# A change to a kernel

A Trainium2 kernel in raw Bass for eight cores. Each change is traced through the code before it is run; then its result is given, and at the end why.

## The inputs

From the reference program:

~~~python
kernel_name = 'mk_prb_d1_jaxref_2048_58958e'
def setup_inputs(seed: int = 0):
    np.random.seed(seed)
    _w = jnp.asarray
    def _L0_attn_setup():
        import jax, jax.numpy as jnp
        import numpy as np
        H = 64
        P = 64
        HID = 2048
        N = 128
        G_ = 1
        LC = 256
        K = 4
        INTER = 2 * HID
        CONV_DIM = INTER + 2 * G_ * N
        PROJ = INTER + CONV_DIM + H
        EPS = 1e-05
        def segment_sum(x):
            T = x.shape[-1]
            xe = jnp.broadcast_to(x[..., None], x.shape + (T,))
            mask_lo = jnp.tril(jnp.ones((T, T), dtype=bool), -1)
            xe = jnp.where(mask_lo, xe, 0.0)
            seg = jnp.cumsum(xe, axis=-2)
            mask = jnp.tril(jnp.ones((T, T), dtype=bool), 0)
            return jnp.where(mask, seg, -jnp.inf)
        key = jax.random.key(seed)
        ks = jax.random.split(key, 4)
        B, S = (4, 1024)
        return {'hidden_states': jax.random.normal(ks[0], (B, S, HID), jnp.float32), 'in_proj_w': jax.random.normal(ks[1], (HID, PROJ), jnp.float32) * 0.02, 'in_proj_b': jnp.zeros((PROJ,), jnp.float32), 'conv_w': jax.random.normal(ks[2], (CONV_DIM, K), jnp.float32) * 0.2, 'dt_bias': jnp.ones((H,), jnp.float32), 'A_log': jnp.log(jnp.arange(1, H + 1, dtype=jnp.float32)), 'D': jnp.ones((H,), jnp.float32), 'norm_weight': jnp.ones((INTER,), jnp.float32), 'out_proj_w': jax.random.normal(ks[3], (INTER, HID), jnp.float32) * 0.02, 'out_proj_b': jnp.zeros((HID,), jnp.float32)}
    _L0_attn_in = _L0_attn_setup()
    def _L0_ffn_setup():
        import jax, jax.numpy as jnp
        import numpy as np
        E, TOPK, H, I = (8, 2, 2048, 4096)
        SOFTCAP = 30.0
        key = jax.random.key(seed)
        ks = jax.random.split(key, 5)
        s = 1.0 / np.sqrt(H)
        si = 1.0 / np.sqrt(I)
        return {'hidden_states': jax.random.normal(ks[0], (4, 2048, H), jnp.float32), 'w_gate': jax.random.normal(ks[1], (H, E), jnp.float32) * s, 'w1': jax.random.normal(ks[2], (E, H, I), jnp.float32) * s, 'w3': jax.random.normal(ks[3], (E, H, I), jnp.float32) * s, 'w2': jax.random.normal(ks[4], (E, I, H), jnp.float32) * si}
    _L0_ffn_in = _L0_ffn_setup()
    _d = {
        "L0_attn_hidden_states": _L0_attn_in["hidden_states"],
        "L0_attn_in_proj_w": _L0_attn_in["in_proj_w"],
        "L0_attn_in_proj_b": _L0_attn_in["in_proj_b"],
        "L0_attn_conv_w": _L0_attn_in["conv_w"],
        "L0_attn_dt_bias": _L0_attn_in["dt_bias"],
        "L0_attn_A_log": _L0_attn_in["A_log"],
        "L0_attn_D": _L0_attn_in["D"],
        "L0_attn_norm_weight": _L0_attn_in["norm_weight"],
        "L0_attn_out_proj_w": _L0_attn_in["out_proj_w"],
        "L0_attn_out_proj_b": _L0_attn_in["out_proj_b"],
        "L0_ffn_w_gate": _L0_ffn_in["w_gate"],
        "L0_ffn_w1": _L0_ffn_in["w1"],
        "L0_ffn_w3": _L0_ffn_in["w3"],
        "L0_ffn_w2": _L0_ffn_in["w2"],
    }
    _x0 = _d["L0_attn_hidden_states"]
    _d["L0_attn_hidden_states"] = jax.random.normal(jax.random.fold_in(jax.random.key(seed), 1), (4, 2048, 2048), dtype=_x0.dtype)
    del _x0
    return _d
~~~

## The kernel

This version passes the check below. Parts that the changes do not touch are left out, as marked.

~~~python
import numpy as np
from collections import namedtuple
from contextlib import ExitStack
import concourse.bacc as bacc
import concourse.bass as bass
import concourse.mybir as mybir
from concourse.bass_utils import run_bass_kernel_spmd
F32 = mybir.dt.float32
BF16 = mybir.dt.bfloat16
I32 = mybir.dt.int32
ALU = mybir.AluOpType
AF = mybir.ActivationFunctionType
AX = mybir.AxisListType
D = 2048
TPC = 1024
H = 64
KCV = 4
INTER = 4096
CONV = 4352
NCT = 34
NK = 16
NFT = 32
EPS = 1e-5
NBT = [8, 8, 6, 4, 4, 3, 3, 2]
NSP = 3
HBT = [4, 4, 3]
NTILE = sum(NBT)
ORDER = [3, 4, 5, 6, 0, 1, 2, 7]
NSMALL = 4
EW = [128 * (HBT[r] if r < NSP else NBT[r]) for r in range(8)]
NPS = [2 if r < NSP else 1 for r in range(8)]
RING = 6
def before(r, count):
    return sum(count[q] for q in ORDER[:ORDER.index(r)])
def small(r):
    return ORDER.index(r) < NSMALL
TB0 = [before(r, NBT) for r in range(8)]
Job = namedtuple("Job", "kind main ft u0 nu q s")
XI = 24
def projection_jobs():
    jobs, u, q, s = [], 0, 0, 0
    def add(kind, main, ft, nu, conv, staged):
        nonlocal u, q, s
        jobs.append(Job(kind, main, ft, u, nu, q if conv else None, s if staged else None))
        u, q, s = u + nu, q + int(conv), s + int(staged)
# ... lines 46 to 48 left out
    for ft in range(NFT):
# ... lines 50 to 54 left out
    for ft in range(NFT):
        add("hs", 1, ft, 2, True, True)
    for ft in range(NFT):
        add("gate", 1, ft, 2, False, True)
    return jobs
JOBS = projection_jobs()
JH = [3 + ft if ft < XI else 6 + ft for ft in range(NFT)]
JDT, JB, JC = XI + 3, XI + 4, XI + 5
CONVS = [job for job in JOBS if job.q is not None]
WR = 6
N2, NPRE = 38, 42
SLOT_OF = {n: (n - NPRE + 1) * 176 // (len(JOBS) - NPRE) - 1 for n in range(NPRE, len(JOBS))}
JOB_AT = {slot: n for n, slot in SLOT_OF.items()}
class Own:
    def __init__(self, eng, sem):
        self.eng, self.sem, self.n = eng, sem, 0
    def mark(self, inst):
        inst.then_inc(self.sem, 1)
        self.n += 1
    def settle(self):
        self.eng.wait_ge(self.sem, self.n)
    def step(self, inst):
        self.mark(inst)
        self.settle()
def build_nc():
    nc = bacc.Bacc("TRN2", target_bir_lowering=False)
    es = ExitStack()
    def din(name, shape):
        return nc.dram_tensor(name, list(shape), F32, kind="ExternalInput").ap()
    def dint(name, shape, dtype):
        return nc.dram_tensor(name, list(shape), dtype, kind="Internal").ap()
# ... lines 86 to 112 left out
    o_out = nc.dram_tensor("o_out", [TPC, D], F32, kind="ExternalOutput").ap()
# ... lines 114 to 123 left out
    def sbt(name, shape, dtype=F32):
        return es.enter_context(nc.sbuf_tensor(name, list(shape), dtype)).ap()
    def sem(name):
        return es.enter_context(nc.semaphore(name))
    def sems(name, n):
        return [sem(f"{name}{i}") for i in range(n)]
    id128b = sbt("id128b", (128, 128), BF16)
# ... lines 131 to 139 left out
    prev3 = sbt("prev3", (128, NCT * 3))
    sb_ba = sbt("sb_ba", (128, NCT))
    w3ba = sbt("w3ba", (128, NCT))
    sb_bg = sbt("sb_bg", (128, NFT))
    sb_dexp = sbt("sb_dexp", (128, 32))
    sb_nw = sbt("sb_nw", (128, 32))
    sb_hm = sbt("sb_hm", (128, 1))
    sb_wg = sbt("sb_wg", (128, NK * 8), BF16)
    sb_badt = sbt("sb_badt", (64, 1))
    sb_dtb = sbt("sb_dtb", (64, 1))
    aneg = sbt("aneg", (64, 1))
    epsc = sbt("epsc", (128, 1))
    bnst = sbt("bnst", (128, 2 * 24))
# ... lines 153 to 164 left out
    MEM = 50688
    mem = es.enter_context(nc.sbuf_tensor("mem", [128, MEM], F32))
    def sf(o, n, parts=128):
        return mem.ap()[0:parts, o:o + n]
    def sb(o, n, parts=128):
        return mem.ap().bitcast(BF16)[0:parts, 2 * o:2 * o + n]
# ... lines 171 to 173 left out
    def kept(o):
        return Kept(sf(o, 512), sf(o + 512, 512), sf(o + 1024, 512),
                    [sb(o + 1536 + i * 512, TPC) for i in range(2)], sb(o + 2560, TPC),
                    sb(o + 3072, TPC), sf(o + 3584, 1024), sf(o + 4608, INTER))
    ebT, wT, decB, apart, bT, cm, gt, s0 = kept(16384)
    kept_p, kept_s = sf(16384, 8704), sf(15872, 8704)
    sk = kept(15872)
# ... lines 181 to 192 left out
    def w_buf(n):
        return wring[n % WR] if n < N2 else wring[(n - N2) % 2]
# ... lines 195 to 206 left out
    def xg_half(r, b):
        w = EW[r] * NPS[r]
        return sb((8192 if small(r) else 0) + b * 4 * w, 8 * w)
    def xg(r, k):
        w = EW[r] * NPS[r]
        return sb((8192 if small(r) else 0) + k * w // 2, w)
    def h_tile(r, it):
        w = EW[r] * NPS[r]
        return sb((12288 if small(r) else 8192) + it * w // 2, w)
    def yTb(r, b):
        return (yT_small if small(r) else yT_large)[b]
    def rowsb(r, b):
        return (rows_small if small(r) else rows_large)[b]
    def s1b(r, b):
        return (s1_small if small(r) else s1_large)[b]
    eb = [[sf((i * 2 + j) * 512, 512) for j in range(2)] for i in range(2)]
    hsg = [sb(2048, 4096), sb(12288, 4096)]
    sgg = [sb(4096, 4096), sb(6144, 4096)]
    sbf = [[sb(o + c * 256, 512) for c in range(8)] for o in (8192, 29696)]
    hsw = [sb(10240 + i * 256, 512) for i in range(4)]
    sst = [sf(11264 + i * 512, 512) for i in range(2)]
    stmp = sf(14336, 512)
    eax = [sf(14848 + i * 512, 512) for i in range(2)]
    hsT = [sb(24576 + i * 2048, 4096) for i in range(2)]
    mt = [sb(28672 + i * 256, 512) for i in range(2)]
    sq = [sb(29184 + i * 256, 512) for i in range(2)]
    y1 = [sf(31744 + i * 512, 512) for i in range(2)]
    yt = [sf(32768 + i * 512, 512) for i in range(2)]
    xgr = [sb(34304 + ft * 512, TPC) for ft in range(NFT)]
    woc = [sb(i * 8192, 16384) for i in range(2)]
    xr = [sf(16384 + i * 512, 512) for i in range(2)]
    ya = [sf(17408 + i * 512, 512) for i in range(2)]
    yb = [sf(18432 + i * 512, 512) for i in range(2)]
    ob = [sf(19456 + i * 512, 512) for i in range(2)]
    bo_s = sf(20480, D)
    psb = [es.enter_context(nc.psum_tensor(f"psb{i}", [128, 512], F32)) for i in range(8)]
    def psf(i, n=512, p=128):
        return psb[i].ap()[0:p, 0:n]
    def psh(i, n=1024, p=128):
        return psb[i].ap().bitcast(BF16)[0:p, 0:n]
    cs_ld, cg_ld, cs_ms, aneg_ex, cs_dv, tb_in = (sem(n) for n in (
# ... lines 248 to 258 left out
        sem(n) for n in ("sc_ac", "sc_df", "sc_ex", "sc_w", "tm_tr", "tm_ev", "bt_tr", "bt_ev",
                         "ht_tr", "tw_ev", "u0_mm", "s0_ev"))
    ap_rdy, ap_ld, g_mm, g_ev, dc_mm, dc_ev = (sem(n) for n in (
        "ap_rdy", "ap_ld", "g_mm", "g_ev", "dc_mm", "dc_ev"))
    sv_st, sv_ld = sem("sv_st"), sem("sv_ld")
    hg_ld, sg_ld = sems("hg_ld", 2), sems("sg_ld", 2)
    sa_mm, er_act, ea_act, mt_rdy, yd_mm, yo_mm, y1_rdy, yt_rdy, ys_rdy, xg_rdy = (
        sem(n) for n in ("sa_mm", "er_act", "ea_act", "mt_rdy", "yd_mm", "yo_mm", "y1_rdy",
                         "yt_rdy", "ys_rdy", "xg_rdy"))
    hx_tr, hx_ev, hw_rdy, us_mm, dk_rdy, ss_rdy, sb_rdy, sq_rdy, ss_mm = (sem(n) for n in (
        "hx_tr", "hx_ev", "hw_rdy", "us_mm", "dk_rdy", "ss_rdy", "sb_rdy", "sq_rdy", "ss_mm"))
    rs_act, rs_rdy, op_mm, op_ev, bo_ld = (sem(n) for n in (
        "rs_act", "rs_rdy", "op_mm", "op_ev", "bo_ld"))
    wo_ld, xr_ld, o_st = sems("wo_ld", 4), sems("xr_ld", 2), sems("o_st", 2)
    xz_rdy = sem("xz_rdy")
    fw_ld, xg_ld, sc_st = sems("fw_ld", RING), sems("xg_ld", 3), sems("sc_st", 2)
    ti_tr, ti_ev6, ti_ev7, fa_mm, fa_act, fa_ev, fb_mm, fb_ev, to_tr, to_ev = (
        sem(n) for n in ("ti_tr", "ti_ev6", "ti_ev7", "fa_mm", "fa_act", "fa_ev",
                         "fb_mm", "fb_ev", "to_tr", "to_ev"))
    dv_own, ac_own, gp_own = sem("dv_own"), sem("ac_own"), sem("gp_own")
    NCS = 12
    NTG = [(NBT[r] + 3) // 4 for r in range(8)]
# ... lines 281 to 283 left out
    TO_ALL, FB_ALL = 16 * sum(NTG), 16 * sum(NPS)
    NU = JOBS[-1].u0 + 2
    U2 = JOBS[N2].u0
    def pj_bank(u):
        return u % 3 if u < U2 else u % 2
    def pairs(r):
        return 2 if small(r) else 3
    def pair_bank(r, q):
        return 2 + 2 * (q % 2) if small(r) else 2 * (q % 3)
    def down_bank(r, q):
        return 2 + q % 4 if small(r) else q % 6
    def spills(s):
        return len([i for i in range(NFT, s + 1) if i % 3 == s % 3])
    def sync_program(sp_):
        def halo_load(i):
            sp_.dma_start(out=ln_x[i % 3], in_=x_halo[i * 128:(i + 1) * 128, :]
                          ).then_inc(ln_ld[i % 3], 16)
# ... lines 301 to 324 left out
        for i in range(3):
            for hh in range(2):
                sp_.dma_start(out=apart[hh][i * 32:(i + 1) * 32, :],
                              in_=a16[i][hh * 32:(hh + 1) * 32, :]).then_inc(ap_ld, 16)
        for job in JOBS:
            if job.s is None or not job.main:
# ... lines 331 to 349 left out
        sp_.wait_ge(fb_mm, FB0[7])
        sp_.wait_ge(ti_ev6, NTILE)
        sp_.wait_ge(ti_ev7, NTILE)
        sp_.dma_start(out=kept_s, in_=sv_d).then_inc(sv_ld, 16)
        for g in range(8):
            if g >= 2:
                sp_.wait_ge(xg_rdy, 8 * (g - 1))
            sp_.dma_start(out=hsg[g % 2].rearrange("p (f t) -> p f t", f=4),
                          in_=hs_d[4 * g:4 * g + 4, :, :].rearrange("f p t -> p f t")
                          ).then_inc(hg_ld[g % 2], 16)
            sp_.dma_start(out=sgg[g % 2].rearrange("p (f t) -> p f t", f=4),
                          in_=sg_d[4 * g:4 * g + 4, :, :].rearrange("f p t -> p f t")
                          ).then_inc(sg_ld[g % 2], 16)
        sp_.wait_ge(xg_rdy, 64)
        sp_.wait_ge(sc_st[0], 32 * NTILE)
        sp_.wait_ge(sc_st[1], 32 * NTILE)
        sp_.dma_start(out=bo_s, in_=bo_b).then_inc(bo_ld, 16)
        for n in range(34):
# ... lines 368 to 381 left out
    def gpsimd_program(gp):
# ... lines 383 to 399 left out
        for n in range(N2):
# ... lines 401 to 403 left out
            if n == N2 - 3:
                gp.wait_ge(tb_in, 16)
                gp.wait_ge(rt_rec, 1)
                for j in range(16):
                    gp.indirect_dma_start(
                        out=tab_d, out_offset=bass.IndirectOffsetOnAxis(ap=sidx[:, j:j + 1], axis=0),
                        in_=rec[:, j, :], in_offset=None).then_inc(tb_sc, 16)
        def ring_free(n):
            r, s = ORDER[n // 48], n % 48
            if s < 32:
                gp.wait_ge(fa_mm, FP0[r] + (s + 1) * NPS[r])
            else:
                gp.wait_ge(fb_mm, FB0[r] + (s - 31) * NPS[r])
# ... lines 417 to 432 left out
        def gather(r, t):
            n = TB0[r] + t
            if n >= 3:
                gp.wait_ge(ti_tr, 2 * (n - 2))
            gp.indirect_dma_start(
                out=xgs[n % 3], out_offset=None, in_=xn_d,
                in_offset=bass.IndirectOffsetOnAxis(ap=tokI[:, n:n + 1], axis=0),
                bounds_check=TPC - 1, oob_is_err=False).then_inc(xg_ld[n % 3], 16)
        def scatter(r, c):
            gp.wait_ge(to_ev, TO0[r] + 4 * (c + 1) * NTG[r])
            for t in range(NBT[r]):
                n = TB0[r] + t
                gp.indirect_dma_start(
                    out=y2_quart,
                    out_offset=bass.IndirectOffsetOnAxis(ap=destI[:, c * NTILE + n:c * NTILE + n + 1],
                                                         axis=0),
                    in_=rowsb(r, c % 2)[:, t * 512:(t + 1) * 512], in_offset=None,
                    bounds_check=8 * TPC - 1, oob_is_err=False).then_inc(sc_st[c % 2], 16)
        job_weights(38)
        gp.wait_ge(dc_ev, 1)
# ... lines 453 to 469 left out
        for i, r in enumerate(ORDER):
            for s in range(48):
# ... lines 472 to 483 left out
                if s == 47:
                    scatter(r, 1)
                if i >= 1 and s == 2:
                    scatter(ORDER[i - 1], 2)
                if i >= 1 and s == 5:
                    scatter(ORDER[i - 1], 3)
        scatter(7, 2)
        scatter(7, 3)
        def weigh(g, c):
            n = 7 * g + c
            gp.wait_ge(hx_ev, 4 * g + c // 2 + 1)
            if n >= 4:
                gp.wait_ge(us_mm, n - 3)
            gp.tensor_tensor(hsw[n % 4].rearrange("p (h d) -> p h d", h=8),
                             hsT[g % 2][:, c * 512:(c + 1) * 512].rearrange("p (h d) -> p h d", h=8),
                             sk.wT[:, c * 64 + g * 8:c * 64 + g * 8 + 8].unsqueeze(2).to_broadcast(
                                 [128, 8, 64]),
                             op=ALU.mult).then_inc(hw_rdy, 1)
        def decay(g, c):
            n = 7 * g + c
            if n >= 1:
                gp.wait_ge(ss_rdy, n)
            s_in = sk.s0[:, g * 512:(g + 1) * 512] if c == 0 else sst[c % 2]
            gp.tensor_tensor(stmp.rearrange("p (h d) -> p h d", h=8),
                             s_in.rearrange("p (h d) -> p h d", h=8),
                             sk.decB[:, c * 64 + g * 8:c * 64 + g * 8 + 8].unsqueeze(2).to_broadcast(
                                 [128, 8, 64]),
                             op=ALU.mult).then_inc(dk_rdy, 1)
        gp.wait_ge(sv_ld, 16)
        for c in range(7):
            weigh(0, c)
            if c < 6:
                decay(0, c)
        for u in range(64):
            g, k = u // 8, u % 8
            if k == 0:
                decay(g, 6)
            if g < 7:
                if k >= 2:
                    decay(g + 1, k - 2)
                if k % 2 == 1:
                    weigh(g + 1, k - 1)
                    if k < 7:
                        weigh(g + 1, k)
            gp.wait_ge(y1_rdy, u + 1)
            gp.wait_ge(yt_rdy, u + 1)
            gp.tensor_tensor(yt[u % 2], yt[u % 2], y1[u % 2], op=ALU.add).then_inc(ys_rdy, 1)
        gp.wait_ge(xg_rdy, 64)
        gp.wait_ge(ss_mm, 64)
        for dc in range(4):
            if dc >= 2:
                gp.wait_ge(op_mm, 8 * (dc - 1))
            for i in range(8):
                gp.dma_start(out=woc[dc % 2][:, i * 2048:(i + 1) * 2048], in_=wo_t[dc, i, :, :]
                             ).then_inc(wo_ld[(dc % 2) * 2 + i // 4], 16)
    def tensor_program(pe):
        pe.wait_ge(cg_ld, 80)
        pe.wait_ge(cs_ms, 1)
        def rows_norm(i):
            pe.wait_ge(ln_nrm, i + 1)
            src, bank = (ln_bf[i % 2], 3) if i < 8 else (ln_bfm, 6)
            for g in range(2):
                if i >= 1:
                    pe.wait_ge((ln_ev3, ln_ev4)[g], i)
                for j in range(8):
                    m = pe.transpose(psh(bank + g)[:, j * 128:(j + 1) * 128],
                                     src[:, (g * 8 + j) * 128:][:, 0:128], id128b)
                m.then_inc(ln_tr, 1)
        def router_scores():
            pe.wait_ge(ln_ev3, 16)
            pe.wait_ge(ln_ev4, 16)
            for t in range(8):
                for k in range(NK):
                    m = pe.matmul(psf(7)[:, t * 8:(t + 1) * 8],
                                  x0[k][:, t * 128:(t + 1) * 128],
                                  sb_wg[:, k * 8:(k + 1) * 8],
                                  start=(k == 0), stop=(k == NK - 1))
            m.then_inc(rt_mm, 1)
        def router_counts():
            pe.wait_ge(rt_mask, 1)
            pe.wait_ge(rt_th, 1)
            pe.matmul(psf(7)[:, 0:64], trib, rmaskb, start=True, stop=True)
            pe.matmul(psf(7)[:, 64:128], onesb, rmaskb, start=True, stop=True).then_inc(rt_cnt, 1)
        for i in range(8):
            rows_norm(i)
# ... lines 569 to 602 left out
        def halo_rows(ft):
            pe.wait_ge(st_rdy, ft + 1)
            if ft >= 2:
                pe.wait_ge(tw_ev, ft - 1)
            for i in range(8):
                m = pe.transpose(psh(3 + ft % 2)[:, i * 128:(i + 1) * 128],
                                 st[ft % 3][:, i * 128:(i + 1) * 128], id128b)
            m.then_inc(ht_tr, 1)
        def halo_state(g):
            pe.wait_ge(tw_ev, 4 * g + 4)
            if g >= 1:
                pe.wait_ge(s0_ev, g)
            for i in range(8):
                m = pe.matmul(psf(5), bTh[:, i * 128:(i + 1) * 128],
                              hswh[g % 2][:, i * 512:(i + 1) * 512],
                              start=(i == 0), stop=(i == 7))
            m.then_inc(u0_mm, 1)
# ... lines 620 to 631 left out
        for ft in range(2, NFT):
# ... lines 633 to 671 left out
            if ft == XI + 6:
                pe.wait_ge(g_ev, 2)
                pe.matmul(psf(6), onesf, dtv[:, 0:512], start=True, stop=True).then_inc(dc_mm, 1)
        project(38)
        halo_rows(30)
# ... lines 677 to 709 left out
        def rows_out(r, dt_i):
            pe.wait_ge(fb_ev, FB0[r] + (dt_i + 1) * NPS[r])
            for g in range(NTG[r]):
                n = TO0[r] + dt_i * NTG[r] + g
                if n >= 2:
                    pe.wait_ge(to_ev, n - 1)
                for t in range(g * 4, min(g * 4 + 4, NBT[r])):
                    m = pe.transpose(psf(6 + n % 2)[:, (t % 4) * 128:(t % 4 + 1) * 128],
                                     yTb(r, dt_i % 2)[:, t * 128:(t + 1) * 128], id128fs)
                m.then_inc(to_tr, 1)
# ... lines 720 to 770 left out
        def spread(u):
            g, hf, j = u // 8, (u % 8) // 4, u % 4
            if u >= 1:
                pe.wait_ge(er_act, 2 * u)
                pe.wait_ge(ea_act, u)
            h0 = 8 * g + 2 * j
            a_t = sk.apart[h0 // 32][:, hf * 512:(hf + 1) * 512]
            for hh in range(2):
                q = h0 % 32 + hh
                pe.matmul(psf(hh), selb[:, q:q + 1].to_broadcast([128, 128]), a_t,
                          start=True, stop=False)
                pe.matmul(psf(hh), id128b, maskb.unsqueeze(1).to_broadcast([128, 4, 128]),
                          start=False, stop=True).then_inc(sa_mm, 1)
            for hh in range(2):
                q = h0 % 32 + hh
                m = pe.matmul(psb[2].ap()[hh * 64:(hh + 1) * 64, :],
                              selb[:, q:q + 1].to_broadcast([128, 64]), a_t,
                              start=True, stop=True)
            m.then_inc(sa_mm, 1)
        def hs_rows(g, cc):
            n = 4 * g + cc
            pe.wait_ge(hg_ld[g % 2], 16 * (g // 2 + 1))
            if n >= 1:
                pe.wait_ge(hx_ev, n)
            for c in (2 * cc, 2 * cc + 1):
                for j in range(4):
                    m = pe.transpose(psh(5)[:, (c % 2) * 512 + j * 128:][:, 0:128],
                                     hsg[g % 2][:, j * 1024 + c * 128:][:, 0:128], id128b)
            m.then_inc(hx_tr, 1)
        def state_in(g, c):
            n = 7 * g + c
            pe.wait_ge(hw_rdy, n + 1)
            if n >= 1:
                pe.wait_ge(ss_rdy, n)
            pe.matmul(psf(6), sk.bT[:, c * 128:(c + 1) * 128], hsw[n % 4], start=True, stop=True
                      ).then_inc(us_mm, 1)
        def squares(u):
            hf = (u % 8) // 4
            pe.wait_ge(sq_rdy, u + 1)
            for c in range(4):
                m = pe.matmul(psf(7)[:, hf * 4 + c:hf * 4 + c + 1],
                              sq[u % 2][:, c * 128:(c + 1) * 128], onesb[:, 0:1],
                              start=(u == 0 and c == 0), stop=(u == 63 and c == 3))
            m.then_inc(ss_mm, 1)
        pe.wait_ge(fb_ev, FB_ALL)
        pe.wait_ge(to_ev, TO_ALL)
        pe.wait_ge(sv_ld, 16)
        spread(0)
        for cc in range(4):
            hs_rows(0, cc)
        for c in range(6):
            state_in(0, c)
        for u in range(64):
            g, k = u // 8, u % 8
            hf, j = k // 4, k % 4
            if u < 63:
                spread(u + 1)
            if k == 0:
                state_in(g, 6)
            if g < 7:
                if k % 2 == 0:
                    hs_rows(g + 1, k // 2)
                if k >= 2:
                    state_in(g + 1, k - 2)
            pe.wait_ge(sb_rdy, 8 * g + hf * 4 + 4)
            if u >= 1:
                pe.wait_ge(yt_rdy, u)
            for c4 in range(4):
                c = hf * 4 + c4
                m = pe.matmul(psf(4)[:, c4 * 128:(c4 + 1) * 128],
                              sbf[g % 2][c][:, j * 128:(j + 1) * 128],
                              sk.cm[:, c * 128:(c + 1) * 128], start=True, stop=True)
            m.then_inc(yo_mm, 1)
            if u >= 1:
                pe.wait_ge(y1_rdy, u)
            for hh in range(2):
                pe.wait_ge(mt_rdy, 2 * u + hh + 1)
                for c4 in range(4):
                    c = hf * 4 + c4
                    m = pe.matmul(psb[3].ap()[hh * 64:(hh + 1) * 64, c4 * 128:(c4 + 1) * 128],
                                  hsT[g % 2][:, c * 512 + j * 128 + hh * 64:][:, 0:64],
                                  mt[hh][:, c4 * 128:(c4 + 1) * 128], start=True, stop=True)
            m.then_inc(yd_mm, 1)
            if u >= 2:
                squares(u - 2)
        squares(62)
        squares(63)
        pe.wait_ge(y1_rdy, 64)
        for n in range(32):
            dc, t = n // 8, n % 8
            if n >= 4:
                pe.wait_ge(op_ev, n - 3)
            for ft in range(NFT):
                if t == 0 and ft % 16 == 0:
                    pe.wait_ge(wo_ld[(dc % 2) * 2 + ft // 16], 64 * (dc // 2 + 1))
                m = pe.matmul(psf(n % 4), xgr[ft][:, t * 128:(t + 1) * 128],
# ... lines 867 to 869 left out
    def scalar_program(ac):
        own = Own(ac, ac_own)
        def ln_root(i):
            ls = lnst[:, (i % 2) * 4:(i % 2) * 4 + 4]
            ac.wait_ge(ln_va, i + 1)
            ac.activation(ls[:, 2:3], ls[:, 1:2], AF.Sqrt, bias=epsc).then_inc(ln_sq, 1)
# ... lines 876 to 889 left out
        def ln_columns(t):
            xt = sb((8192 if t < 8 else 0) + 4096, 8 * TPC).rearrange("p (k c) -> p k c", k=8)
            ac.wait_ge(ln_tr, 2 * t + 2)
            ac.activation(xt[:, :, (t % 8) * 128:(t % 8 + 1) * 128],
                          psh(4 if t < 8 else 7).rearrange("p (k c) -> p k c", k=8), AF.Identity
                          ).then_inc(ln_ev4, 1)
# ... lines 896 to 904 left out
        def softplus(main):
            ac.wait_ge(dt_mm, 2 * main + 2)
            for hf in range(2):
                own.mark(ac.activation(dtp[:, hf * 512:(hf + 1) * 512], psf(6 + hf, 512, 64),
                                       AF.Identity, bias=sb_badt))
            own.settle()
            own.step(ac.activation(dtv, dtp, AF.Abs))
            own.step(ac.activation(dtv, dtv, AF.Exp, scale=-1.0))
            ac.activation(dtv, dtv, AF.Ln, bias=1.0).then_inc(dt_ln, 1)
# ... lines 914 to 932 left out
        def stage_free(s):
            if s >= 3 + NFT:
                ac.wait_ge(st_sp[s % 3], 16 * spills(s - 3))
            elif s >= 3:
                ac.wait_ge(ht_tr, s - 2)
        def silu(job):
            ac.wait_ge(cv_rdy, job.q + 1)
            if job.kind == "hs":
                stage_free(job.s)
                ac.activation(st[job.s % 3], acc[job.q % 2], AF.Silu).then_inc(st_rdy, 1)
            elif job.kind == "B":
                if job.main:
                    ac.wait_ge(bt_tr, 1)
                ac.activation(bch, acc[job.q % 2], AF.Silu).then_inc(bc_rdy, 1)
            else:
                ac.activation(cm, acc[job.q % 2], AF.Silu).then_inc(bc_rdy, 1)
        def halo_state(g):
            ac.wait_ge(u0_mm, g + 1)
            ac.activation(s0[:, g * 512:(g + 1) * 512], psf(5), AF.Identity, scale=sb_hm
                          ).then_inc(s0_ev, 1)
# ... lines 953 to 961 left out
        for ft in range(NFT):
# ... lines 963 to 973 left out
            if ft == 1:
                ac.wait_ge(bt_tr, 1)
                ac.activation(bTh, psh(3), AF.Identity).then_inc(bt_ev, 1)
            if ft >= 7 and ft % 4 == 3:
                halo_state(ft // 4 - 1)
# ... lines 979 to 996 left out
            if ft == XI + 4:
                ac.wait_ge(bt_tr, 2)
                ac.activation(bT, psh(7), AF.Identity).then_inc(bt_ev, 1)
            if ft == XI + 5:
                ac.wait_ge(g_mm, 1)
# ... lines 1002 to 1022 left out
        def rows_in(r):
            for t in range(NBT[r]):
                n = TB0[r] + t
                ac.wait_ge(ti_tr, 2 * n + 1)
                ac.activation(xg_half(r, 0).rearrange("p (k c) -> p k c", k=8)
                              [:, :, t * 128:(t + 1) * 128],
                              psh(6).rearrange("p (k c) -> p k c", k=8), AF.Identity
                              ).then_inc(ti_ev6, 1)
# ... lines 1031 to 1055 left out
        def decays(u):
            g, hf, j = u // 8, (u % 8) // 4, u % 4
            h0 = 8 * g + 2 * j
            for hh in range(2):
                ac.wait_ge(sa_mm, 3 * u + hh + 1)
                if u >= 2:
                    ac.wait_ge(mt_rdy, 2 * (u - 2) + hh + 1)
                for c4 in range(4):
                    q = (hf * 4 + c4) * 64 + h0 + hh
                    e = ac.activation(eb[u % 2][hh][:, c4 * 128:(c4 + 1) * 128],
                                      psf(hh)[:, c4 * 128:(c4 + 1) * 128], AF.Exp,
                                      bias=sk.ebT[:, q:q + 1])
                e.then_inc(er_act, 1)
            ac.wait_ge(sa_mm, 3 * u + 3)
            if u >= 2:
                ac.wait_ge(yt_rdy, u - 1)
            ac.activation(eax[u % 2], psf(2), AF.Exp).then_inc(ea_act, 1)
        def hs_rows(g, cc):
            ac.wait_ge(hx_tr, 4 * g + cc + 1)
            ac.activation(hsT[g % 2][:, cc * 1024:(cc + 1) * 1024], psh(5), AF.Identity
                          ).then_inc(hx_ev, 1)
        def state_copy(g, c):
            if c == 0:
                s_in = sk.s0[:, g * 512:(g + 1) * 512]
            else:
                s_in = sst[c % 2]
                ac.wait_ge(ss_rdy, 7 * g + c)
            if g == 1 and c == 0:
                ac.wait_ge(sc_st[0], 32 * NTILE)
            ac.activation(sbf[g % 2][c], s_in, AF.Identity).then_inc(sb_rdy, 1)
        def square(u):
            g, hf, j = u // 8, (u % 8) // 4, u % 4
            ac.wait_ge(xg_rdy, u + 1)
            if u >= 2:
                ac.wait_ge(ss_mm, u - 1)
            ac.activation(sq[u % 2], xgr[4 * g + j][:, hf * 512:(hf + 1) * 512], AF.Square
                          ).then_inc(sq_rdy, 1)
        ac.wait_ge(sv_ld, 16)
        decays(0)
        for cc in range(4):
            hs_rows(0, cc)
        for c in range(7):
            state_copy(0, c)
        for u in range(64):
            g, k = u // 8, u % 8
            if u < 63:
                decays(u + 1)
            if g < 7 and k % 2 == 0:
                hs_rows(g + 1, k // 2)
            if u >= 1:
                square(u - 1)
            if k == 0:
                state_copy(g, 7)
            elif g < 7:
                state_copy(g + 1, k - 1)
        square(63)
        ac.wait_ge(ss_mm, 64)
        ac.activation(rstd, psf(7, 8), AF.Sqrt, bias=epsc, scale=1.0 / INTER).then_inc(rs_act, 1)
    def vector_program(ve):
        own = Own(ve, dv_own)
# ... lines 1116 to 1118 left out
        def e8(ap_):
            return ap_.rearrange("p (i e) -> p i e", e=8)
        def over_e(ap_):
            return ap_.unsqueeze(2).to_broadcast([128, 8, 8])
        def over_i(ap_):
            return ap_.unsqueeze(1).to_broadcast([128, 8, 8])
        th, ex, pr, v, oh1, oh2, off, tot, sl, t1, m1, m2, sm, pe_, pr_, po = rts
        iota = rtc[:, 0:8]
        def router_max():
            ve.wait_ge(rt_th, 1)
            own.step(ve.reduce_max(sm[:, 0:8], e8(th), axis=AX.X))
            ve.tensor_tensor(e8(ex), e8(th), over_e(sm[:, 0:8]), op=ALU.subtract).then_inc(rt_mx, 1)
        def router_choice():
            ve.wait_ge(rt_ex, 1)
# ... lines 1133 to 1217 left out
        def ln_factors(t):
            ls = lnst[:, (t % 2) * 4:(t % 2) * 4 + 4]
            ve.wait_ge(ln_sq, t + 1)
            own.step(ve.reciprocal(ls[:, 2:3], ls[:, 2:3]))
            ve.scalar_tensor_tensor(ls[:, 3:4], ls[:, 0:1], -1.0, ls[:, 2:3], op0=ALU.mult,
                                    op1=ALU.mult).then_inc(ln_sc, 1)
        def ln_columns(t):
            xt = sb(8192 if t < 8 else 0, 8 * TPC).rearrange("p (k c) -> p k c", k=8)
            ve.wait_ge(ln_tr, 2 * t + 1)
            ve.tensor_copy(xt[:, :, (t % 8) * 128:(t % 8 + 1) * 128],
                           psh(3 if t < 8 else 6).rearrange("p (k c) -> p k c", k=8)
                           ).then_inc(ln_ev3, 1)
        for i in range(10):
            if i < 8:
                ln_stats(i)
            if 1 <= i <= 8:
                ln_factors(i - 1)
            if i >= 2:
                ln_columns(i - 2)
        ve.wait_ge(cs_ld, 16 * NCS)
        ve.wait_ge(aneg_ex, 1)
        ve.tensor_scalar(aneg, aneg, -1.0, None, op0=ALU.mult)
        ve.tensor_tensor(sb_badt, sb_badt, sb_dtb, op=ALU.add)
        ve.tensor_tensor(w3ba, sb_ba, convw.rearrange("p (c k) -> p c k", k=4)[:, :, 3],
                         op=ALU.mult).then_inc(cs_dv, 1)
        ve.tensor_tensor(bah, sb_ba[:, 33:34], sb_hm, op=ALU.mult).then_inc(cs_dv, 1)
        ve.wait_ge(ln_nrm, 8)
# ... lines 1245 to 1247 left out
        def dt_sum(main):
            ve.wait_ge(dt_ln, main + 1)
            ve.scalar_tensor_tensor(dtp, dtp, 0.0, dtv, op0=ALU.max, op1=ALU.add
                                    ).then_inc(dt_rdy, 1)
            ve.wait_ge(dt_rdy, main + 1)
# ... lines 1253 to 1267 left out
        def halo_rows(ft):
            g = ft // 4
            ve.wait_ge(ht_tr, ft + 1)
            if g >= 2 and ft % 4 == 0:
                ve.wait_ge(u0_mm, g - 1)
            out = hswh[g % 2].rearrange("p (i f) -> p i f", i=8)[:, :, (ft % 4) * 128:][:, :, 0:128]
            ve.tensor_tensor(out.rearrange("p i (h d) -> p i h d", h=2),
                             psh(3 + ft % 2).rearrange("p (i h d) -> p i h d", i=8, h=2),
                             whT.rearrange("p (i h) -> p i h", i=8)[:, :, 2 * ft:2 * ft + 2]
                             .unsqueeze(3).to_broadcast([128, 8, 2, 64]),
                             op=ALU.mult).then_inc(tw_ev, 1)
        dt_sum(0)
        own.step(ve.tensor_scalar(tmpd, dtp, aneg, None, op0=ALU.mult))
# ... lines 1281 to 1286 left out
        ve.tensor_tensor(wex, wex, dtp, op=ALU.mult).then_inc(sc_w, 1)
# ... lines 1288 to 1292 left out
        for ft in range(2, NFT):
# ... lines 1294 to 1335 left out
            if ft == XI + 3:
                ve.wait_ge(tm_tr, 2)
                ve.wait_ge(xn_st, 128)
                ve.tensor_copy(ebT, psf(6)).then_inc(tm_ev, 1)
                ve.tensor_copy(wT, psf(7)).then_inc(tm_ev, 1)
            if ft == XI + 6:
                ve.wait_ge(dc_mm, 1)
# ... lines 1343 to 1361 left out
        def rows_in(r):
            for t in range(NBT[r]):
                n = TB0[r] + t
                ve.wait_ge(ti_tr, 2 * n + 2)
                ve.tensor_copy(xg_half(r, 1).rearrange("p (k c) -> p k c", k=8)
                               [:, :, t * 128:(t + 1) * 128],
                               psh(7).rearrange("p (k c) -> p k c", k=8)).then_inc(ti_ev7, 1)
        def rows_out(r, dt_i):
            c = dt_i // 4
            if dt_i % 4 == 0:
# ... lines 1372 to 1374 left out
                if c >= 2 or r != ORDER[0]:
                    ve.wait_ge(sc_st[c % 2], 32 * TB0[r] + (16 * NBT[r] if c >= 2 else 0))
            rows = rowsb(r, c % 2).rearrange("p (t d) -> p t d", d=512)
            for g in range(NTG[r]):
# ... lines 1379 to 1388 left out
        for i, r in enumerate(ORDER):
            w = EW[r]
            if i == NSMALL:
                ve.wait_ge(sc_st[0], 32 * TB0[r])
                ve.wait_ge(sc_st[1], 32 * TB0[r])
            for it in range(NFT):
                if i == 0 and it == 16:
# ... lines 1396 to 1407 left out
            for dt_i in range(16):
                if dt_i >= 1:
                    rows_out(r, dt_i - 1)
                n = JOB_AT.get(i * 48 + 32 + dt_i)
                if n is not None and JOBS[n].kind == "hs":
                    conv(JOBS[n])
            rows_out(r, 15)
        def state_sum(g, c):
            n = 7 * g + c
            ve.wait_ge(us_mm, n + 1)
            ve.wait_ge(dk_rdy, n + 1)
            if 8 * g + c >= 1:
                ve.wait_ge(sb_rdy, 8 * g + c)
            ve.tensor_tensor(sst[(c + 1) % 2], stmp, psf(6), op=ALU.add).then_inc(ss_rdy, 1)
        def gate(u):
            g, hf, j = u // 8, (u % 8) // 4, u % 4
            ft = 4 * g + j
            ve.wait_ge(ys_rdy, u + 1)
            ve.wait_ge(sg_ld[g % 2], 16 * (g // 2 + 1))
            ve.scalar_tensor_tensor(xgr[ft][:, hf * 512:(hf + 1) * 512], yt[u % 2],
                                    sb_nw[:, ft:ft + 1],
                                    sgg[g % 2][:, j * 1024 + hf * 512:][:, 0:512],
                                    op0=ALU.mult, op1=ALU.mult).then_inc(xg_rdy, 1)
        ve.wait_ge(sv_ld, 16)
        ve.wait_ge(sc_st[0], 32 * NTILE)
        ve.wait_ge(sc_st[1], 32 * NTILE)
        for c in range(6):
            state_sum(0, c)
        for u in range(64):
            g, k = u // 8, u % 8
            hf, j = k // 4, k % 4
            for hh in range(2):
                ve.wait_ge(er_act, 2 * u + hh + 1)
                if u >= 1:
                    ve.wait_ge(yd_mm, u)
                ve.tensor_tensor(mt[hh], eb[u % 2][hh], sk.gt[:, hf * 512:(hf + 1) * 512],
                                 op=ALU.mult).then_inc(mt_rdy, 1)
            if u >= 1:
                gate(u - 1)
            ve.wait_ge(yo_mm, u + 1)
            ve.wait_ge(ea_act, u + 1)
            ve.tensor_tensor(yt[u % 2], psf(4), eax[u % 2], op=ALU.mult).then_inc(yt_rdy, 1)
            if k == 0:
                state_sum(g, 6)
            elif k >= 2 and g < 7:
                state_sum(g + 1, k - 2)
            ve.wait_ge(yd_mm, u + 1)
            ve.scalar_tensor_tensor(y1[u % 2], hsg[g % 2][:, j * 1024 + hf * 512:][:, 0:512],
                                    sb_dexp[:, 4 * g + j:4 * g + j + 1], psf(3),
                                    op0=ALU.mult, op1=ALU.add).then_inc(y1_rdy, 1)
        gate(63)
        ve.wait_ge(rs_act, 1)
        own.step(ve.reciprocal(rstd, rstd))
        ve.wait_ge(bo_ld, 16)
        for n in range(32):
            dc, t = n // 8, n % 8
# ... lines 1464 to 1481 left out
def _prep_static(inputs):
    f = np.float32
    W = np.ascontiguousarray
# ... lines 1485 to 1493 left out
    def tile_cols(w, nct):
        return W(w.reshape(NK, 128, nct, 128).transpose(2, 1, 0, 3)
                 .reshape(nct, 128, NK * 128))
# ... lines 1497 to 1546 left out
    for core in range(8):
# ... lines 1548 to 1555 left out
    for core in range(8):
# ... lines 1557 to 1560 left out
~~~

## The check

Each version is built for the chip and then run in the instruction-level simulator with its race detector on. The run must end, and the outputs must be finite and agree with the reference within bounds. A version can fail by a data race, a semaphore race, a deadlock, NaN or inf, wrong values, a read of memory that it has not written, or a refusal by the build. The simulator fills memory that was never written with NaN and refuses most reads of bytes that still belong to an earlier tile.

## Change 1, to the kernel above

~~~diff
--- before.py
+++ after.py
@@ -143,6 +143,8 @@
     sb_bg = sbt("sb_bg", (128, NFT))
     sb_dexp = sbt("sb_dexp", (128, 32))
     sb_nw = sbt("sb_nw", (128, 32))
+    d_part = sbt("d_part", (128, 3 * 32))
+    d_low = sbt("d_low", (128, 32), BF16)
     sb_hm = sbt("sb_hm", (128, 1))
     sb_wg = sbt("sb_wg", (128, NK * 8), BF16)
     sb_badt = sbt("sb_badt", (64, 1))
@@ -223,14 +225,14 @@
     hsg = [sb(2048, 4096), sb(12288, 4096)]
     sgg = [sb(4096, 4096), sb(6144, 4096)]
     sbf = [[sb(o + c * 256, 512) for c in range(8)] for o in (8192, 29696)]
-    hsw = [sb(10240 + i * 256, 512) for i in range(4)]
+    hsw = [sb(10240 + i * 512, 1024) for i in range(2)]
+    dg = [[sb(33792 + i * 192 + p * 64, 128) for p in range(3)] for i in range(2)]
     sst = [sf(11264 + i * 512, 512) for i in range(2)]
     stmp = sf(14336, 512)
     eax = [sf(14848 + i * 512, 512) for i in range(2)]
     hsT = [sb(24576 + i * 2048, 4096) for i in range(2)]
     mt = [sb(28672 + i * 256, 512) for i in range(2)]
     sq = [sb(29184 + i * 256, 512) for i in range(2)]
-    y1 = [sf(31744 + i * 512, 512) for i in range(2)]
     yt = [sf(32768 + i * 512, 512) for i in range(2)]
     xgr = [sb(34304 + ft * 512, TPC) for ft in range(NFT)]
     woc = [sb(i * 8192, 16384) for i in range(2)]
@@ -262,9 +264,9 @@
         "ap_rdy", "ap_ld", "g_mm", "g_ev", "dc_mm", "dc_ev"))
     sv_st, sv_ld = sem("sv_st"), sem("sv_ld")
     hg_ld, sg_ld = sems("hg_ld", 2), sems("sg_ld", 2)
-    sa_mm, er_act, ea_act, mt_rdy, yd_mm, yo_mm, y1_rdy, yt_rdy, ys_rdy, xg_rdy = (
+    sa_mm, er_act, ea_act, mt_rdy, yd_mm, yo_mm, y1_rdy, yt_rdy, dg_rdy, xg_rdy = (
         sem(n) for n in ("sa_mm", "er_act", "ea_act", "mt_rdy", "yd_mm", "yo_mm", "y1_rdy",
-                         "yt_rdy", "ys_rdy", "xg_rdy"))
+                         "yt_rdy", "dg_rdy", "xg_rdy"))
     hx_tr, hx_ev, hw_rdy, us_mm, dk_rdy, ss_rdy, sb_rdy, sq_rdy, ss_mm = (sem(n) for n in (
         "hx_tr", "hx_ev", "hw_rdy", "us_mm", "dk_rdy", "ss_rdy", "sb_rdy", "sq_rdy", "ss_mm"))
     rs_act, rs_rdy, op_mm, op_ev, bo_ld = (sem(n) for n in (
@@ -489,16 +491,14 @@
                     scatter(ORDER[i - 1], 3)
         scatter(7, 2)
         scatter(7, 3)
-        def weigh(g, c):
-            n = 7 * g + c
-            gp.wait_ge(hx_ev, 4 * g + c // 2 + 1)
-            if n >= 4:
-                gp.wait_ge(us_mm, n - 3)
-            gp.tensor_tensor(hsw[n % 4].rearrange("p (h d) -> p h d", h=8),
-                             hsT[g % 2][:, c * 512:(c + 1) * 512].rearrange("p (h d) -> p h d", h=8),
-                             sk.wT[:, c * 64 + g * 8:c * 64 + g * 8 + 8].unsqueeze(2).to_broadcast(
-                                 [128, 8, 64]),
-                             op=ALU.mult).then_inc(hw_rdy, 1)
+        def d_diagonal(u):
+            ft = 4 * (u // 8) + u % 4
+            if u >= 2:
+                gp.wait_ge(yd_mm, u - 1)
+            for p in range(3):
+                m = gp.tensor_scalar(dg[u % 2][p], id128b, d_part[:, p * 32 + ft:p * 32 + ft + 1],
+                                     None, op0=ALU.mult)
+            m.then_inc(dg_rdy, 1)
         def decay(g, c):
             n = 7 * g + c
             if n >= 1:
@@ -510,24 +510,18 @@
                                  [128, 8, 64]),
                              op=ALU.mult).then_inc(dk_rdy, 1)
         gp.wait_ge(sv_ld, 16)
-        for c in range(7):
-            weigh(0, c)
-            if c < 6:
-                decay(0, c)
+        for c in range(6):
+            decay(0, c)
+        gp.wait_ge(sc_st[1], 32 * NTILE)
+        d_diagonal(0)
         for u in range(64):
             g, k = u // 8, u % 8
+            if u < 63:
+                d_diagonal(u + 1)
             if k == 0:
                 decay(g, 6)
-            if g < 7:
-                if k >= 2:
-                    decay(g + 1, k - 2)
-                if k % 2 == 1:
-                    weigh(g + 1, k - 1)
-                    if k < 7:
-                        weigh(g + 1, k)
-            gp.wait_ge(y1_rdy, u + 1)
-            gp.wait_ge(yt_rdy, u + 1)
-            gp.tensor_tensor(yt[u % 2], yt[u % 2], y1[u % 2], op=ALU.add).then_inc(ys_rdy, 1)
+            if g < 7 and k >= 2:
+                decay(g + 1, k - 2)
         gp.wait_ge(xg_rdy, 64)
         gp.wait_ge(ss_mm, 64)
         for dc in range(4):
@@ -791,7 +785,7 @@
             n = 4 * g + cc
             pe.wait_ge(hg_ld[g % 2], 16 * (g // 2 + 1))
             if n >= 1:
-                pe.wait_ge(hx_ev, n)
+                pe.wait_ge(hw_rdy, n)
             for c in (2 * cc, 2 * cc + 1):
                 for j in range(4):
                     m = pe.transpose(psh(5)[:, (c % 2) * 512 + j * 128:][:, 0:128],
@@ -799,10 +793,11 @@
             m.then_inc(hx_tr, 1)
         def state_in(g, c):
             n = 7 * g + c
-            pe.wait_ge(hw_rdy, n + 1)
+            pe.wait_ge(hw_rdy, 4 * g + c // 2 + 1)
             if n >= 1:
                 pe.wait_ge(ss_rdy, n)
-            pe.matmul(psf(6), sk.bT[:, c * 128:(c + 1) * 128], hsw[n % 4], start=True, stop=True
+            pe.matmul(psf(6), sk.bT[:, c * 128:(c + 1) * 128],
+                      hsw[c // 2 % 2][:, (c % 2) * 512:(c % 2 + 1) * 512], start=True, stop=True
                       ).then_inc(us_mm, 1)
         def squares(u):
             hf = (u % 8) // 4
@@ -816,10 +811,11 @@
         pe.wait_ge(to_ev, TO_ALL)
         pe.wait_ge(sv_ld, 16)
         spread(0)
-        for cc in range(4):
-            hs_rows(0, cc)
-        for c in range(6):
-            state_in(0, c)
+        hs_rows(0, 0)
+        for cc in range(3):
+            hs_rows(0, cc + 1)
+            state_in(0, 2 * cc)
+            state_in(0, 2 * cc + 1)
         for u in range(64):
             g, k = u // 8, u % 8
             hf, j = k // 4, k % 4
@@ -843,13 +839,18 @@
             m.then_inc(yo_mm, 1)
             if u >= 1:
                 pe.wait_ge(y1_rdy, u)
+            pe.wait_ge(dg_rdy, u + 1)
+            for p in range(3):
+                pe.matmul(psf(3), dg[u % 2][p], hsg[g % 2][:, j * 1024 + hf * 512:][:, 0:512],
+                          start=(p == 0), stop=False)
             for hh in range(2):
                 pe.wait_ge(mt_rdy, 2 * u + hh + 1)
                 for c4 in range(4):
                     c = hf * 4 + c4
                     m = pe.matmul(psb[3].ap()[hh * 64:(hh + 1) * 64, c4 * 128:(c4 + 1) * 128],
                                   hsT[g % 2][:, c * 512 + j * 128 + hh * 64:][:, 0:64],
-                                  mt[hh][:, c4 * 128:(c4 + 1) * 128], start=True, stop=True)
+                                  mt[hh][:, c4 * 128:(c4 + 1) * 128], start=False,
+                                  stop=(c4 == 3))
             m.then_inc(yd_mm, 1)
             if u >= 2:
                 squares(u - 2)
@@ -1092,10 +1093,12 @@
                           ).then_inc(sq_rdy, 1)
         ac.wait_ge(sv_ld, 16)
         decays(0)
-        for cc in range(4):
-            hs_rows(0, cc)
-        for c in range(7):
-            state_copy(0, c)
+        hs_rows(0, 0)
+        for cc in range(3):
+            hs_rows(0, cc + 1)
+            state_copy(0, 2 * cc)
+            state_copy(0, 2 * cc + 1)
+        state_copy(0, 6)
         for u in range(64):
             g, k = u // 8, u % 8
             if u < 63:
@@ -1235,6 +1238,13 @@
             if i >= 2:
                 ln_columns(i - 2)
         ve.wait_ge(cs_ld, 16 * NCS)
+        d_rest = d_part[:, 64:96]
+        for p in range(3):
+            own.step(ve.tensor_copy(d_low, sb_dexp if p == 0 else d_rest))
+            own.step(ve.tensor_copy(d_part[:, p * 32:(p + 1) * 32], d_low))
+            if p < 2:
+                own.step(ve.tensor_tensor(d_rest, sb_dexp if p == 0 else d_rest,
+                                          d_part[:, p * 32:(p + 1) * 32], op=ALU.subtract))
         ve.wait_ge(aneg_ex, 1)
         ve.tensor_scalar(aneg, aneg, -1.0, None, op0=ALU.mult)
         ve.tensor_tensor(sb_badt, sb_badt, sb_dtb, op=ALU.add)
@@ -1419,10 +1429,22 @@
             if 8 * g + c >= 1:
                 ve.wait_ge(sb_rdy, 8 * g + c)
             ve.tensor_tensor(sst[(c + 1) % 2], stmp, psf(6), op=ALU.add).then_inc(ss_rdy, 1)
+        def weigh(g, cc):
+            n = 4 * g + cc
+            ve.wait_ge(hx_ev, n + 1)
+            if n >= 2:
+                q = n - 2
+                ve.wait_ge(us_mm, 7 * (q // 4) + min(2 * (q % 4) + 2, 7))
+            ve.tensor_tensor(hsw[cc % 2].rearrange("p (c h d) -> p c h d", c=2, h=8),
+                             psh(5).rearrange("p (c h d) -> p c h d", c=2, h=8),
+                             sk.wT.rearrange("p (c h) -> p c h", c=8)
+                             [:, 2 * cc:2 * cc + 2, g * 8:g * 8 + 8].unsqueeze(3).to_broadcast(
+                                 [128, 2, 8, 64]),
+                             op=ALU.mult).then_inc(hw_rdy, 1)
         def gate(u):
             g, hf, j = u // 8, (u % 8) // 4, u % 4
             ft = 4 * g + j
-            ve.wait_ge(ys_rdy, u + 1)
+            ve.wait_ge(y1_rdy, u + 1)
             ve.wait_ge(sg_ld[g % 2], 16 * (g // 2 + 1))
             ve.scalar_tensor_tensor(xgr[ft][:, hf * 512:(hf + 1) * 512], yt[u % 2],
                                     sb_nw[:, ft:ft + 1],
@@ -1431,8 +1453,11 @@
         ve.wait_ge(sv_ld, 16)
         ve.wait_ge(sc_st[0], 32 * NTILE)
         ve.wait_ge(sc_st[1], 32 * NTILE)
-        for c in range(6):
-            state_sum(0, c)
+        weigh(0, 0)
+        for cc in range(3):
+            weigh(0, cc + 1)
+            state_sum(0, 2 * cc)
+            state_sum(0, 2 * cc + 1)
         for u in range(64):
             g, k = u // 8, u % 8
             hf, j = k // 4, k % 4
@@ -1451,10 +1476,11 @@
                 state_sum(g, 6)
             elif k >= 2 and g < 7:
                 state_sum(g + 1, k - 2)
+            if k % 2 == 0 and g < 7:
+                weigh(g + 1, k // 2)
             ve.wait_ge(yd_mm, u + 1)
-            ve.scalar_tensor_tensor(y1[u % 2], hsg[g % 2][:, j * 1024 + hf * 512:][:, 0:512],
-                                    sb_dexp[:, 4 * g + j:4 * g + j + 1], psf(3),
-                                    op0=ALU.mult, op1=ALU.add).then_inc(y1_rdy, 1)
+            ve.wait_ge(yt_rdy, u + 1)
+            ve.tensor_tensor(yt[u % 2], yt[u % 2], psf(3), op=ALU.add).then_inc(y1_rdy, 1)
         gate(63)
         ve.wait_ge(rs_act, 1)
         own.step(ve.reciprocal(rstd, rstd))
~~~

### Trace

1. Diff, hunk by hunk.
- New SBUF `d_part` (128×96 fp32) and `d_low` (128×32 bf16): 384 + 64 bytes a partition.
- `hsw` becomes two buffers of 1024 bf16; `dg` is new (2×3 buffers of 128 bf16); `y1` goes.
- Semaphore `ys_rdy` becomes `dg_rdy`.
- GpSimd: `weigh` and the final `yt += y1` go; `d_diagonal` comes in, with a wait on `sc_st[1]`.
- PE: `hs_rows` waits on `hw_rdy`; `state_in` has new counts and slices; the prologue is interleaved; three diagonal matmuls enter bank 3, and the yd matmuls accumulate.
- ACT: the prologue is interleaved.
- DVE: splits `sb_dexp`; gets `weigh` from bank 5; adds bank 3 into `yt` under `y1_rdy`.

2. Space. Growth is 448 bytes. The allocations on left-out lines prevent a total. The semaphore count is unchanged.

3. Addresses in `mem`, in fp32 columns. `hsw` covers 10240..10752 and 10752..11264, exactly the old span, between `sbf[0]` (ends 10240) and `sst` (starts 11264). `dg[0]` is 33792..33984 and `dg[1]` 33984..34176; `yt` ends at 33792 and `xgr` begins at 34304. No overlap in the last phase.

4. Can an expert-phase tenant still be in 33792..34176? The ring and rows layout is left out. `gp.wait_ge(sc_st[1], 32 * NTILE)` requires two odd-`c` scatters per tile, 16 each, over NTILE tiles: every odd scatter has landed. The last of these waited on `to_ev`, which follows the output transposes and so the down-projection work they read. For even scatters, the program shows yt, ending at 33792, guarded by both waits on DVE; `sbf[1]` on ACT waits for `sc_st[0]` only. A rows pair split at 33792 fits these guards, but that split is on an unseen line. The printed lines show no conflict.

5. The D split on DVE. p=0: `d_low`=bf16(D), part 0 = that, `d_rest` = D − part 0. p=1: `d_low`=bf16(rest), part 1, rest reduced. p=2: `d_low`=bf16(rest), then part 2 overwrites `d_rest`, whose value is already in `d_low`. Each op is `own.step`, so every RAW and WAR is waited on. That matters, because the Trainium skill (VectorE page) says the drain does not make a same-engine read-after-write safe. The extra increments of `dv_own` are tracked in `own.n`. `sb_dexp` is read after `cs_ld`; whether its load is one of the twelve is on left-out lines.

6. `d_diagonal` on GpSimd: inputs `id128b` (SBUF bf16) and a [128,1] fp32 column, output bf16 SBUF, no PSUM. `d_part` was settled by DVE before its layer-norm successors, and GpSimd gets here only after `to_ev` and the scatters; order holds transitively. Each product is a bf16 part times 1 or 0, hence exact. Only p=2 increments `dg_rdy`. Could p=0 be unfinished on another core? Each core takes its share in order, and the increment needs all eight cores to finish p=2, so each has passed p=0 and p=1. The consumer is PE under that semaphore, and no GpSimd op reads `dg`.

7. `dg` reuse. `d_diagonal(u+1)` runs at trip u and waits `yd_mm >= u`. The buffer was last read at u−1, whose last matmul makes `yd_mm` u. u=0: first use of slot 1, no wait. u=62: writes slot 1 for 63 and waits for 62, meaning trips 0..61 done; slot 1 was read at 61. Closed.

8. Bank 3. `pe.wait_ge(y1_rdy, u)` precedes the diagonal matmuls, and `y1_rdy` is now on the DVE add that reads bank 3. The p=0 matmul with `start` writes 128 partitions × 512 columns: it clears and sets bits in all four quadrants. p=1,2 add. The yd matmuls at partitions 0..63 and 64..127 have `start=False`, so they add on set bits. Does `stop` only at `c4 == 3` leave columns open? By the PSUM page `last_mm` has no effect, and `squares` closes its bank with a single last stop too. Column p of `dg` gives D[p]·hs[p,t], the term formerly in `y1`. Matmul order on PE is program order by the PSUM page, so one `yd_mm` increment covers all. `hsg` was waited for by PE in `hs_rows(g, ·)`; SP reloads a slot only after `xg_rdy` 8(g−1), which follows gate, `y1_rdy`, `yd_mm`, hence after these new reads.

9. Bank 5. PE transposes (`hx_tr`), ACT copies (`hx_ev`), then DVE `weigh` waits `hx_ev >= n+1` and reads: ACT and DVE never overlap. The next PE write waits `hw_rdy >= n`, which implies both reads. DVE takes one PSUM input (bf16 reads are allowed) and one SBUF input. Shapes: 1024 = 2×8×64; `wT` 512 = 8×64, slice 2×8, broadcast over 64. The fourth pair includes chunk 7, unused but written.

10. `hsw` reuse. n=2: q=0, `us_mm` 2 (chunks 0,1). n=3: 4. n=4 (g=1): q=2, 6. n=5: q=3, min(8,7)=7, chunk 6. n=6: q=4, 7+2=9. n=31: q=29, 49+4=53. Each count equals the last reader of that slot. `state_in` waits 4g+c//2+1 and reads `hsw[c//2%2]`, half c%2: consistent.

11. Prologue for a cycle. PE: rows 0; rows 1 (hw 1); chunks 0,1; rows 2 (hw 2); chunks 2,3; rows 3 (hw 3); chunks 4,5. DVE: weigh 0, 1, sums 0,1, weigh 2 (us 2), sums 2,3, weigh 3 (us 4), sums 4,5. ACT: rows 0, 1, copies 0,1 (ss 1), rows 2, copies 2,3 (ss 2,3), rows 3, copies 4,5, then 6 (ss 6). Sum 1 wants `sb_rdy` 1, copy 0, already earlier on ACT. GpSimd decays 0..5 want `ss_rdy` n. Every wait names an earlier event.

12. Main loop, u=0: PE spread(1), chunk 6 (hw 4), rows(1,0) (hw 4), yo; DVE mt, yt, sum(0,6), weigh(1,0) needing `hx_ev` 5, which ACT gives after decays(1). PE then needs `dg_rdy` 1 and `mt_rdy`, both available, before DVE waits `yd_mm` 1. u=10 (g=1,k=2): PE rows(2,1) wants hw 9, given by weigh(2,0) at u=8; chunk (2,0) wants hw 9. At u=8, `hsg` for g=2 wants `xg_rdy` 8: gate(7) precedes DVE's `yo_mm` wait, so PE is released. u=63: no next rows, no diagonal; `gate(63)` waits `y1_rdy` 64. No cycle.

13. `yt`: the in-place add waits `yt_rdy` u+1, `gate` waits `y1_rdy` u+1; the removed GpSimd writer takes `ys_rdy` with it, and no printed waiter remains. `hsT` loses its GpSimd reader only.

14. Forecast: the riskiest new access is DVE's read of bank 5, closed by `ve.wait_ge(hx_ev, n + 1)` and `pe.wait_ge(hw_rdy, n)`; the next is `dg` over the old rows, closed by `sc_st[1]` as far as printed lines reach. Residual doubt lies in the unseen layout and space total. The version is expected to pass.

Verdict before the run: it passes the check (chance of passing: 84 in 100).

### Result

The version passed the check. It also gave the right result on a Trainium2 chip.

## Why change 1 passed

A near version failed with a data race:

~~~text
RaceCondition: Single-core race (core 0)
WRITE(mem) without proper synchronization with prior op READ(mem) that updates sc_st1 to 1200, but this WRITE only waited on sc_st1 >= 1184. The prior op is SDMA packets on SWDGE queue 0 (qPoolDynamic) engines 0,1,2,3,4,5,6,7,8,9,10,11,12,13,14,15 (#1079 on engine 0).
Prior Instruction I-4019 :  PL DMACopy out=[dt.float32@y2_d_set:[[512, 8192], [1, 512]]] in=[dt.float32@mem_set+33792:[[50688, 128], [1, 512]], dt.int32@destI_set+150:[[152, 128], [1, 1]], R[Pool_val_8191_4017]] queue=qPoolDynamic mode=Copy oob_is_err=False cce_op=AluOpType.bypass single_packet=False ant_dge_precooked=False  update:S[sc_st1]+=16
[cut]
~~~

From that version to this one:

~~~diff
--- before.py
+++ after.py
@@ -511,7 +511,8 @@
                              op=ALU.mult).then_inc(dk_rdy, 1)
         gp.wait_ge(sv_ld, 16)
-        d_diagonal(0)
         for c in range(6):
             decay(0, c)
+        gp.wait_ge(sc_st[1], 32 * NTILE)
+        d_diagonal(0)
         for u in range(64):
             g, k = u // 8, u % 8
@@ -811,8 +812,9 @@
         pe.wait_ge(sv_ld, 16)
         spread(0)
-        for cc in range(4):
-            hs_rows(0, cc)
-        for c in range(6):
-            state_in(0, c)
+        hs_rows(0, 0)
+        for cc in range(3):
+            hs_rows(0, cc + 1)
+            state_in(0, 2 * cc)
+            state_in(0, 2 * cc + 1)
         for u in range(64):
             g, k = u // 8, u % 8
@@ -848,5 +850,6 @@
                     m = pe.matmul(psb[3].ap()[hh * 64:(hh + 1) * 64, c4 * 128:(c4 + 1) * 128],
                                   hsT[g % 2][:, c * 512 + j * 128 + hh * 64:][:, 0:64],
-                                  mt[hh][:, c4 * 128:(c4 + 1) * 128], start=False, stop=True)
+                                  mt[hh][:, c4 * 128:(c4 + 1) * 128], start=False,
+                                  stop=(c4 == 3))
             m.then_inc(yd_mm, 1)
             if u >= 2:
@@ -1091,8 +1094,10 @@
         ac.wait_ge(sv_ld, 16)
         decays(0)
-        for cc in range(4):
-            hs_rows(0, cc)
-        for c in range(7):
-            state_copy(0, c)
+        hs_rows(0, 0)
+        for cc in range(3):
+            hs_rows(0, cc + 1)
+            state_copy(0, 2 * cc)
+            state_copy(0, 2 * cc + 1)
+        state_copy(0, 6)
         for u in range(64):
             g, k = u // 8, u % 8
@@ -1449,9 +1454,9 @@
         ve.wait_ge(sc_st[0], 32 * NTILE)
         ve.wait_ge(sc_st[1], 32 * NTILE)
-        for c in range(6):
-            if c % 2 == 0:
-                weigh(0, c // 2)
-            state_sum(0, c)
-        weigh(0, 3)
+        weigh(0, 0)
+        for cc in range(3):
+            weigh(0, cc + 1)
+            state_sum(0, 2 * cc)
+            state_sum(0, 2 * cc + 1)
         for u in range(64):
             g, k = u // 8, u % 8
~~~

The easiest place to break was the first write of `dg`. Its buffers start at column 33792, where an odd-`c` output-row buffer lives until its last scatter has read it.

The near version ran `d_diagonal(0)` straight after `gp.wait_ge(sv_ld, 16)`. Its message names the earlier read: a Pool-queue DMA from `mem_set+33792` with `destI_set+150`. That is 3·38 + 36, so `scatter(7, 3)` with t = 0, whose increment brings `sc_st1` to 1200. The write had waited only for 1184, which equals 32·36 + 16·2, the count in the `rows_out` wait for the last `r`. The message is cut before the writer; likely it is `d_diagonal(0)`.

The rule is in the message and on the DMA page: only the full semaphore count shows that a DMA has finished, and issue order on the Pool queue does not. `gp.wait_ge(sc_st[1], 32 * NTILE)` waits for 1216, which covers every odd scatter.

The near code also held a cycle, not run to its end. PE's `hs_rows(0, 2)` needed `hw_rdy` 2 from `weigh(0, 1)`, which DVE placed after `state_sum(0, 0)`. That sum needed a `state_in` placed after all four `hs_rows`. The interleaved prologues break it.

The trace in hindsight. The forecast was right. Step 4 decided it: it asked for the old tenant of 33792 to 34176 and closed the question with 32·NTILE on `sc_st[1]`. Step 11 walked the new prologue and found no cycle. 

Step 4's split of the row buffers at 33792 was a guess, since that layout is left out; the near version's message confirms that an odd-`c` buffer starts there. Steps 2 and 5 left open the space total and whether `cs_ld` covers the load of `sb_dexp`. The pass settles that the build fits and that the checker found no fault there.

To carry over. When a new buffer reuses bytes that an indirect DMA still reads, make the writer wait for that DMA's final semaphore count, even if the same engine issued the DMA. When a PSUM drain moves to another engine, rerun the prologue of every queue for a cycle.
